# A change to a kernel

A Trainium2 kernel in raw Bass. Each change is traced through the code before it is run; then its result is given, and at the end why.

## The inputs

From the reference program:

~~~python
kernel_name = 'mk_gnn_preln_d2_gnn_r64_13ce04'
~~~

The reference program's inputs, by name, type and shape:

~~~text
x: float32 [50000, 256]
src: int32 [12500]
dst: int32 [12500]
edge_attr_64: float32 [12500, 64]
edge_weight: float32 [12500]
L0_gnn_weight: float32 [256, 256]
L1_gnn_Wq: float32 [256, 256]
L1_gnn_Wk: float32 [256, 256]
L1_gnn_Wv: float32 [256, 256]
L1_gnn_W1: float32 [64, 256]
L1_gnn_b1: float32 [256]
L1_gnn_W2: float32 [256, 8]
L1_gnn_b2: float32 [8]
L1_gnn_Wo: float32 [256, 256]
L1_gnn_bo: float32 [256]
~~~

## The kernel

This version passes the check below. Parts that the changes do not touch are left out, as marked.

~~~python
import concourse.bass as bass
import numpy as np
from concourse import mybir
from contextlib import ExitStack
N, E, D, H, FE = 50000, 12500, 256, 8, 64
HD = D // H
P = 128
J = 7
T = -(-E // P)
G = T // J
EP = T * P
GE = J * P
NC = D // P
GH = G * H
EPS = 1e-5
BIG = 1e30
PAD_DST = 65535
SKIP = 1000000.0
QUADS = [list(range(a, min(a + 4, T))) for a in range(0, T, 4)]
NQ = len(QUADS)
NP = T // 2
OCTS = [list(range(a, min(a + 8, T))) for a in range(0, T, 8)]
NO = len(OCTS)
XQ = 4
BR = 6
NB = 3
NROW = N // P
NU = NROW // BR
TAIL = N - NROW * P
def pairs_of(q):
    return [t // 2 for t in QUADS[q] if t % 2 == 0]
def pairs_to(q):
    return 0 if q < 0 else QUADS[q][-1] // 2 + 1
def tiles_to(q):
    return 0 if q < 0 else QUADS[q][-1] + 1
A_UNITS = (1, 0, 1, 0, 1)
B_UNITS = (("pool",), ("pool", "pool"), ("pool", "dve"), ("pool", "pool"))
def bulk_plan():
    plan = {}
    u = 0
    for q in range(NQ):
        for _ in range(A_UNITS[q % len(A_UNITS)]):
            plan.setdefault(("A", q), []).append((u, "dve"))
            u += 1
    for q in range(NQ):
        for e in B_UNITS[q % len(B_UNITS)]:
            if u < NU:
                plan.setdefault(("B", q), []).append((u, e))
                u += 1
    while u < NU:
        plan.setdefault(("S", 0), []).append((u, "pool"))
        u += 1
    return plan
V_BUBBLE = ((4, 1), (6, 1), (8,))
V_EXP = 8
V_SM = sum(sum(v) for v in V_BUBBLE)
PLAN = bulk_plan()
BY = {u: e for v in PLAN.values() for u, e in v}
NTH = {u: sum(1 for w in range(u) if BY[w] == BY[u]) for u in range(NU)}
def gnn_program(nc, x, dst, src, wgt, eattr, W, Wq, Wk, Wv, W1, b1, W2, b2, Wo, bo, out):
    f32 = mybir.dt.float32
    bf16 = mybir.dt.bfloat16
    i32 = mybir.dt.int32
    ALU = mybir.AluOpType
    ACT = mybir.ActivationFunctionType
    AX = mybir.AxisListType.X
    x1_d = nc.dram_tensor("x1_rows", (EP, D), f32, kind="Internal").ap()
    bias_d = nc.dram_tensor("bias_rows", (H, EP), f32, kind="Internal").ap()
    cont_d = nc.dram_tensor("cont", (EP + 1,), f32, kind="Internal").ap()
    ctx = ExitStack()
    with ctx:
        def sb(name, shape, dt=f32):
            return ctx.enter_context(nc.sbuf_tensor(name, shape, dt))
        def sem(name):
            return ctx.enter_context(nc.semaphore(name))
        def sems(name, n):
            return [sem(f"{name}_{i}") for i in range(n)]
        store = sb("store", [P, T * D])
        xr = sb("x_ring", [P, XQ * 4 * D])
        bulk = [sb(f"bulk{i}", [P, BR * D]) for i in range(NB)]
        tailb = sb("bulk_tail", [TAIL, D])
        Wsb, Wqsb, Wksb, Wvsb, Wosb = (sb(n, [P, NC, D]) for n in ("W_sb", "Wq_sb", "Wk_sb", "Wv_sb", "Wo_sb"))
        W1sb = sb("W1_sb", [P, D])
        W2sb = sb("W2_sb", [P, NC, 32])
        b1c = sb("b1_col", [P, NC])
        b2c = sb("b2_col", [P, 1])
        biasT = [sb(f"biasT{i}", [P, 2 * P]) for i in range(2)]
        bob = sb("bo_all", [P, D])
        bo3 = sb("bo_parts", [65, D], bf16)
        ones3 = sb("ones_parts", [65, P], bf16)
        ident = sb("ident", [P, P])
        identb = sb("ident_b", [T, T], bf16)
        contb = sb("cont_b", [T, P], bf16)
        endb = sb("end_b", [T, P], bf16)
        ones = sb("ones", [P, 1])
        iota1 = sb("iota1", [P, P])
        iotap = sb("iota_p", [P, 1])
        epsc = sb("eps", [P, 1])
        fcol = sb("first_col", [T, 1])
        key_step = sb("key_step", [T, P + 1])
        scol = sb("src_col", [P, T])
        wcol = sb("wgt_col", [P, T])
        sg_i = sb("src_gather", [P, T], i32)
        out_i = sb("out_scatter", [P, T], i32)
        slot_i = sb("slot_gather", [P, T], i32)
        patch_i = sb("patch_gather", [T, 1], i32)
        pm = sb("match", [P, T])
        taub = sb("tau", [P, T])
        skipc = sb("skip", [P, T])
        sc = sb("scores", [P, T, H])
        st6 = sb("st6", [P, 8, 6])
        mv = sb("mv", [P, 2, 8, 2])
        sd = sb("sd", [P, 2, 8])
        rs = sb("rs", [P, 2, 8])
        nm = sb("nm", [P, 2, 8])
        bo_r = sb("bo_rest", [P, D])
        bo_p = sb("bo_part", [P, D], bf16)
        flg = [sb(f"flags{i}", [P, 4 * P]) for i in range(2)]
        aT = [sb(f"aT{i}", [P, NC, 4 * P]) for i in range(2)]
        R = sb("stage", [P, 8960])
        col = sb("col", [GH, 4])
        carry = sb("carry", [GH, 2])
        hm = [R[:, i * D:(i + 1) * D] for i in range(8)]
# ... lines 124 to 142 left out
        S = [R[:, 3072 + i * 256:3328 + i * 256] for i in range(2)]
# ... lines 144 to 152 left out
        def slot(t):
            return store[:, t * D:(t + 1) * D]
        def region(p):
            return store[:, 2 * p * D:2 * (p + 1) * D]
        def hT(p):
            return region(p).rearrange("p (c e) -> p c e", c=NC)
        def xrow(t):
            a = (t // 4 % XQ) * 4 + t % 4
            return xr[:, a * D:(a + 1) * D]
        def xpair(p):
            a = (p // 2 % XQ) * 4 + p % 2 * 2
            return xr[:, a * D:(a + 2) * D]
        def xquad(q):
            a = q % XQ * 4
            return xr[:, a * D:(a + len(QUADS[q])) * D].rearrange("p (j d) -> p j d", d=D)
        def x1_rows(q):
            return x1_d.rearrange("(t p) d -> p t d", p=P)[:, QUADS[q][0]:QUADS[q][-1] + 1, :]
        bank = [ctx.enter_context(nc.psum_tensor(f"bank{i}", [P, 512], f32)) for i in range(8)]
        s_src, s_idx, s_w, s_wB, s_bo = (sem(n) for n in ("src_rows_in", "index_rows_in", "weights_in", "weights_late_in", "bo_in"))
# ... lines 172 to 177 left out
        st_x = sems("x1_stored", XQ)
        st_bias, s_bias = sems("bias_stored", 2), sem("bias_in")
        ef_in, sb_in = sems("ef_in", 2), sems("src_bcast_in", 2)
        var, sdr, rsr = sem("var_ready"), sem("sd_ready"), sem("rstd_ready")
        hr, hw, tA, fl, flc, sca, wA, x1r = (sem(n) for n in (
            "h_ready", "message_ready", "messages_in_psum", "flags_in_psum", "flags_ready", "scanned",
            "layer0_in_psum", "x1_ready"))
        abv, ky, km = sem("above_ready"), sem("keys_in_psum"), sem("keys_matched")
        eTp, eTs, hdp, hds, bps, bev = (sem(n) for n in (
            "eT_in_psum", "eT_ready", "hid_in_psum", "hid_ready", "bias_in_psum", "bias_ready"))
        s_slot, s_pt, s_pst = sem("slots_ready"), sem("patch_in"), sem("patch_stored")
        hs, hx, tS, cS, eP, sS, spP, cD, kP, qP, cQ, pr, rd = (sem(n) for n in (
            "hsrc_ready", "hdst_ready", "hsrcT_in_psum", "hsrcT_ready", "ends_in_psum", "spread_ready",
            "hdstT_in_psum", "hdstT_ready", "k_in_psum", "q_in_psum", "q_ready", "qk_ready", "score_ready"))
        s_flag, x_sb, x_ps, s_sm, pe_sm, act_sm, al_ps, s_al = (sem(n) for n in (
            "flags_loaded", "scores_ready", "scoresT_in_psum", "dve_softmax", "pe_softmax", "act_softmax",
            "pe_answer", "alpha_ready"))
        vP, vS, wv, tC, scc, fl2, flc2, wo, o4 = (sem(n) for n in (
            "v_in_psum", "v_ready", "weighted_v", "weighted_in_psum", "attn_scanned", "flags2_in_psum",
            "flags2_ready", "wo_in_psum", "out_rows_ready"))
        s_sc = sem("rows_scattered")
        bld, bst = sems("bulk_loaded", NB), sems("bulk_stored", NB)
        badd = {"pool": sem("bulk_added_pool"), "dve": sem("bulk_added_dve")}
        s_tail, s_tail2, s_tail3 = sem("tail_loaded"), sem("tail_added"), sem("tail_stored")
        def need(eng, s, value):
            if value > 0:
                eng.wait_ge(s, value)
        xb = x[0:NROW * P, :].rearrange("(p n) d -> p (n d)", p=P)
        ob = out[0:NROW * P, :].rearrange("(p n) d -> p (n d)", p=P)
        def load_unit(sp, u):
            if u < NU:
                need(sp, bst[u % NB], 16 * (u // NB))
                sp.dma_start(bulk[u % NB][:, :], xb[:, u * BR * D:(u + 1) * BR * D]).then_inc(bld[u % NB], 16)
        def store_unit(sp, u):
            sp.wait_ge(badd[BY[u]], NTH[u] + 1)
            sp.dma_start(ob[:, u * BR * D:(u + 1) * BR * D], bulk[u % NB][:, :]).then_inc(bst[u % NB], 16)
        def bulk_turns(sp, step):
            for u, _ in PLAN.get(step, []):
                load_unit(sp, u + NB - 1)
                store_unit(sp, u)
        def bulk_adds(eng, engine, name, step):
            for u, e in PLAN.get(step, []):
                if e == name:
                    eng.wait_ge(bld[u % NB], 16 * (u // NB + 1))
                    v = bulk[u % NB][:, :].rearrange("p (r d) -> p r d", d=D)
                    engine.tensor_tensor(v, v, bob[:, None, :].to_broadcast([P, BR, D]), ALU.add).then_inc(badd[name], 1)
        block = ctx.enter_context(nc.Block())
        @block.sync
        def _(sp):
            sp.dma_start(src_i, src.rearrange("(t p) -> t p", p=P)).then_inc(s_src, 16)
            sp.dma_start(dst_i, dst[0:EP].rearrange("(t p) -> t p", p=P)).then_inc(s_idx, 16)
            sp.dma_start(nxt_i, dst[1:EP + 1].rearrange("(t p) -> t p", p=P)).then_inc(s_idx, 16)
            sp.dma_start(w_r, wgt.rearrange("(t p) -> t p", p=P)).then_inc(s_idx, 16)
            sp.dma_start(W1sb[0:FE, :], W1).then_inc(s_w, 16)
            sp.dma_start(W1sb[FE:P, :], W1).then_inc(s_w, 16)
            sp.wait_ge(pdve, 1)
            sp.dma_start(W2sb[:, :, 0:H], W2.rearrange("(c p) n -> p c n", p=P)).then_inc(s_w, 16)
            sp.dma_start(b1c[:, :], b1.rearrange("(c p) -> p c", p=P), allow_slow_non_contiguous=True).then_inc(s_w, 16)
            for k in range(4):
                sp.dma_start(b2c[32 * k:32 * k + H, :], b2.rearrange("(n o) -> n o", o=1),
                             allow_slow_non_contiguous=True).then_inc(s_w, 16)
            sp.dma_start(Wsb[:, :, :], W.rearrange("(c p) n -> p c n", p=P)).then_inc(s_w, 16)
            sp.dma_start(bob[:, :], bo[None, :].to_broadcast([P, D])).then_inc(s_bo, 16)
            def load_ef(o):
                if o < NO:
                    n = len(OCTS[o])
                    need(sp, eTp, o - 1)
                    sp.dma_start(ef[o % 2][:, 0:n * FE].rearrange("p (j f) -> p j f", f=FE),
                                 eattr.rearrange("(t p) f -> p t f", p=P)[:, 8 * o:8 * o + n, :]).then_inc(ef_in[o % 2], 16)
            def load_src(q):
                if q < NQ:
                    n = len(QUADS[q]) * P
                    need(sp, abv, q - 1)
                    if q == 0:
                        sp.wait_ge(s_cols, 1)
                    sp.dma_start(sbc[q % 2][:, 0:n],
                                 src[4 * q * P:4 * q * P + n][None, :].to_broadcast([T, n])).then_inc(sb_in[q % 2], 16)
            load_ef(0)
            load_ef(1)
            for u in range(NB - 1):
                load_unit(sp, u)
            sp.wait_ge(s_rows, 1)
            sp.dma_start(cont_d[1:EP + 1].rearrange("(t p) -> t p", p=P), w_eq).then_inc(s_cont_d, 16)
            sp.dma_start(cont_d[0:1].rearrange("(a b) -> a b", a=1), w_zero).then_inc(s_cont_d, 16)
            sp.wait_ge(s_cont_d, 32)
            load_src(0)
            load_src(1)
            for m, sbuf in ((Wq, Wqsb), (Wk, Wksb), (Wv, Wvsb), (Wo, Wosb)):
                sp.dma_start(sbuf[:, :, :], m.rearrange("(c p) n -> p c n", p=P)).then_inc(s_wB, 16)
            def store_bias(o):
                n = len(OCTS[o]) // 4
                sp.wait_ge(bev, o + 1)
                for k in range(4):
                    r, half = k // 2, k % 2
                    rows = bias_d.rearrange("n (i r e) -> n r i e", r=2, e=P)[:, r, 4 * o + half * n:4 * o + half * n + max(n, 1), :]
                    if n or half == 0:
                        w = max(n, 1) * P
                        sp.dma_start(rows, biasT[o % 2][32 * k:32 * k + H, 0:w]
                                     .rearrange("n (i e) -> n i e", e=P)).then_inc(st_bias[o % 2], 16)
            def store_x1(q):
                sp.wait_ge(x1r, pairs_to(q))
                sp.dma_start(x1_rows(q), xquad(q)).then_inc(st_x[q % XQ], 16)
            for q in range(NQ + 1):
                if q < NQ:
                    load_src(q + 2)
                    if q % 2 == 0:
                        load_ef(q // 2 + 2)
                if q >= 1:
                    store_x1(q - 1)
                if q % 2 == 0 and q > 0:
                    store_bias(q // 2 - 1)
                bulk_turns(sp, ("A", q))
            def load_x1(q):
                if q < NQ:
                    need(sp, spP, pairs_to(q - XQ))
                    sp.dma_start(xquad(q), x1_rows(q)).then_inc(x1_in[q % 4], 16)
            store_bias(NO - 1)
            sp.wait_ge(s_pt, 16)
            sp.dma_start(x1_d.rearrange("(t p) d -> p t d", p=P)[P - 1:P, :, :].rearrange("o t d -> (o t) d"),
                         patch).then_inc(s_pst, 16)
            sp.wait_ge(s_pst, 16)
            for q in range(3):
                load_x1(q)
            for q in range(NQ):
                load_x1(q + 3)
                bulk_turns(sp, ("B", q))
                if q == 1:
                    sp.wait_ge(bps, NO)
                    sp.wait_ge(km, NP)
                    for k, flags in enumerate((f_cont, f_next)):
                        sp.dma_start(flags, cont_d[k:EP + k].rearrange("(g e) -> g e", g=G)[:, None, :]
                                     .to_broadcast([G, H, GE])).then_inc(s_flag, 16)
                    for i in range(2):
                        sp.wait_ge(st_bias[i], 16 * sum(4 if len(OCTS[o]) > 2 else 2 for o in range(i, NO, 2)))
                    sp.dma_start(bias_all, bias_d.rearrange("n (g e) -> g n e", g=G)).then_inc(s_bias, 16)
            bulk_turns(sp, ("S", 0))
            sp.dma_start(tailb[:, :], x[NROW * P:N, :]).then_inc(s_tail, 16)
            sp.wait_ge(s_tail2, 1)
            sp.dma_start(out[NROW * P:N, :], tailb[:, :]).then_inc(s_tail3, 16)
            sp.wait_ge(spP, NP)
            for q in range(NQ):
                if q == XQ - 1:
                    sp.wait_ge(s_al, 1)
                need(sp, o4, pairs_to(q - XQ))
                sp.dma_start(xquad(q), x1_rows(q)).then_inc(xc_in[q % 4], 16)
        @block.gpsimd
        def _(pool):
            nc.gpsimd.memset(ident[:, :], 0.0).then_inc(s_cst, 1)
            nc.gpsimd.memset(diff, 0.0).then_inc(s_cst, 1)
            nc.gpsimd.iota(iota_i, pattern=[[1, P]], base=1, channel_multiplier=0).then_inc(s_cst, 1)
            nc.gpsimd.iota(iotap_i, pattern=[[0, 1]], base=0, channel_multiplier=1).then_inc(s_cst, 1)
            pool.wait_ge(s_cst, 4)
            nc.gpsimd.affine_select(out=ident[:, :], in_=ident[:, :], compare_op=ALU.not_equal, fill=1.0, base=0,
                                    pattern=[[-1, P]], channel_multiplier=1).then_inc(s_cst2, 1)
            nc.gpsimd.affine_select(out=diff, in_=diff, compare_op=ALU.not_equal, fill=1.0, base=0,
                                    pattern=[[-1, T]], channel_multiplier=1).then_inc(s_cst2, 1)
            pool.wait_ge(s_cst2, 2)
            nc.gpsimd.affine_select(out=diff, in_=diff, compare_op=ALU.not_equal, fill=-1.0, base=1,
                                    pattern=[[-1, T]], channel_multiplier=1).then_inc(s_cst2, 1)
            def gather_src(q):
                if q < NQ:
                    need(pool, xs_in[q % 4], 64 * (q // 4))
                    for t in QUADS[q]:
                        pool.indirect_dma_start(slot(t), None, x, bass.IndirectOffsetOnAxis(
                            ap=sg_i[:, t:t + 1], axis=0)).then_inc(xs_in[q % 4], 16)
            def gather_dst(q):
                if q < NQ:
                    need(pool, st_x[q % XQ], 16 * (q // XQ))
                    for t in QUADS[q]:
                        pool.indirect_dma_start(xrow(t), None, x, bass.IndirectOffsetOnAxis(
                            ap=out_i[:, t:t + 1], axis=0), bounds_check=N - 1,
                            oob_is_err=False).then_inc(xd_in[q % 4], 16)
            def overlay(q):
                if q < NQ:
                    need(pool, ov_in[q % 4], 64 * (q // 4))
                    for t in QUADS[q]:
                        pool.indirect_dma_start(slot(t), None, x1_d, bass.IndirectOffsetOnAxis(
                            ap=slot_i[:, t:t + 1], axis=0), bounds_check=EP - 1,
                            oob_is_err=False).then_inc(ov_in[q % 4], 16)
            pool.wait_ge(s_sg, 1)
            gather_src(0)
            gather_src(1)
            pool.wait_ge(s_cols, 1)
            gather_dst(0)
            gather_src(2)
            gather_dst(1)
            pool.wait_ge(s_bo, 16)
            for q in range(NQ):
                gather_src(q + 3)
                gather_dst(q + 2)
            for i in range(XQ):
                pool.wait_ge(st_x[i], 16 * len(range(i, NQ, XQ)))
            pool.wait_ge(s_patch_i, 1)
            pool.indirect_dma_start(patch, None, x1_d, bass.IndirectOffsetOnAxis(
                ap=patch_i[:, 0:1], axis=0)).then_inc(s_pt, 16)
            pool.wait_ge(s_pst, 16)
            pool.wait_ge(s_slot, 1)
            overlay(0)
            overlay(1)
            overlay(2)
            for q in range(NQ):
                overlay(q + 3)
                bulk_adds(pool, nc.gpsimd, "pool", ("B", q))
            bulk_adds(pool, nc.gpsimd, "pool", ("S", 0))
            pool.wait_ge(s_tail, 16)
            nc.gpsimd.tensor_tensor(tailb[:, :], tailb[:, :], bob[0:TAIL, :], ALU.add).then_inc(s_tail2, 1)
            for i in range(NB):
                pool.wait_ge(bst[i], 16 * len(range(i, NU, NB)))
            pool.wait_ge(s_tail3, 16)
            for t in range(T):
                pool.wait_ge(o4, t // 2 + 1)
                pool.indirect_dma_start(out, bass.IndirectOffsetOnAxis(ap=out_i[:, t:t + 1], axis=0),
                                        slot(t), None, bounds_check=N - 1, oob_is_err=False).then_inc(s_sc, 16)
            pool.wait_ge(s_sc, 16 * T)
        @block.scalar
        def _(act):
            def sqrt(k, n):
                act.wait_ge(var, k + 1)
                nc.scalar.activation(sd[:, k % 2, 0:n], mv[:, k % 2, 0:n, 1], ACT.Sqrt, bias=epsc[:, :]).then_inc(sdr, 1)
            act.wait_ge(pdve, 1)
            nc.scalar.activation(sd[:, 1, 0:1], epsc[:, :], ACT.Sqrt)
            act.wait_ge(s_w, 144)
            act.wait_ge(s_cols, 1)
            def relu(q, j):
                t = QUADS[q][j]
                if j == 0:
                    act.wait_ge(rsr, q + 1)
                    need(act, tA, q - 1)
                nc.scalar.activation(hm[t % 8], slot(t), ACT.Relu, bias=nm[:, q % 2, j:j + 1],
                                     scale=rs[:, q % 2, j:j + 1]).then_inc(hr, 1)
            def weigh(q, j):
                t = QUADS[q][j]
                act.wait_ge(hr, t + 1)
                nc.scalar.activation(hm[t % 8], hm[t % 8], ACT.Copy, scale=wcol[:, t:t + 1]).then_inc(hw, 1)
            def flags(q, ready, done, free):
                n = len(QUADS[q]) * P
                act.wait_ge(ready, q + 1)
                need(act, free, q - 1)
                nc.scalar.copy(flg[q % 2][:, 0:n], bank[2][:, 0:n]).then_inc(done, 1)
            def messages(q):
                if q < NQ:
                    n = len(QUADS[q])
                    relu(q, 0)
                    for j in range(1, n):
                        relu(q, j)
                        weigh(q, j - 1)
                    weigh(q, n - 1)
            def mlp_in(o):
                n = len(OCTS[o]) // 2 * P
                act.wait_ge(eTp, o + 1)
                need(act, hdp, 4 * o)
                nc.scalar.copy(eT2[:, 0:n], bank[6][:, 0:n]).then_inc(eTs, 1)
            def mlp_hid(o, c):
                n = len(OCTS[o]) // 2 * P
                if c == 0:
                    need(act, bps, o)
                for r in range(2):
                    act.wait_ge(hdp, 4 * o + 2 * c + r + 1)
                    nc.scalar.activation(hid[:, c, r, 0:n], bank[6 + r][:, 0:n], ACT.Relu,
                                         bias=b1c[:, c:c + 1]).then_inc(hds, 1)
            def mlp_out(o):
                n = len(OCTS[o]) * P // 4
                act.wait_ge(bps, o + 1)
                need(act, st_bias[o % 2], 64 * (o // 2))
                nc.scalar.activation(biasT[o % 2][:, 0:n], bank[7][:, 0:n], ACT.Identity, bias=b2c[:, :]).then_inc(bev, 1)
            sqrt(0, len(QUADS[0]))
            messages(0)
            sqrt(1, len(QUADS[1]))
            for q in range(NQ):
                if q % 2 == 0:
                    mlp_in(q // 2)
                flags(q, fl, flc, sca)
                if q % 2 == 0 and q > 0:
                    mlp_out(q // 2 - 1)
                messages(q + 1)
                if q + 2 < NQ:
                    sqrt(q + 2, len(QUADS[q + 2]))
                mlp_hid(q // 2, q % 2)
                if q == NQ - 1 and q % 2 == 0:
                    mlp_hid(q // 2, 1)
            mlp_out(NO - 1)
            def relu_b(q, j):
                n = len(QUADS[q])
                if j == 0:
                    act.wait_ge(rsr, NQ + q + 1)
                k = (NQ + q) % 2
                t = QUADS[q][j % n]
                row, done = (slot(t), hs) if j < n else (xrow(t), hx)
                nc.scalar.activation(row, row, ACT.Relu, bias=nm[:, k, j:j + 1],
                                     scale=rs[:, k, j:j + 1]).then_inc(done, 1)
            act.wait_ge(bps, NO)
            act.wait_ge(sca, NQ)
            sqrt(NQ, 8)
            for j in range(8):
                relu_b(0, j)
            sqrt(NQ + 1, 8)
            def copy_hT(p):
                act.wait_ge(tS, p + 1)
                nc.scalar.copy(region(p), bank[p % 2][:, :]).then_inc(cS, 1)
            def copy_hd(p):
                act.wait_ge(spP, p + 1)
                need(act, qP, p - 1)
                nc.scalar.copy(hd[p % 2].rearrange("p c e -> p (c e)"), bank[2 + p % 2][:, :]).then_inc(cD, 1)
            def copy_q(p):
                act.wait_ge(qP, p + 1)
                need(act, pr, p - 1)
                nc.scalar.activation(qsb[p % 2], bank[5][:, :], ACT.Copy, scale=float(1.0 / np.sqrt(HD))).then_inc(cQ, 1)
            for q in range(NQ):
                rest = list(range(2 * len(QUADS[q + 1]))) if q + 1 < NQ else []
                half = len(rest) // 2
                for i, p in enumerate(pairs_of(q)):
                    copy_hT(p)
                    if p > 0:
                        copy_q(p - 1)
                    copy_hd(p)
                    for j in rest[i * half:(i + 1) * half]:
                        relu_b(q + 1, j)
                if q + 2 < NQ:
                    sqrt(NQ + q + 2, 2 * len(QUADS[q + 2]))
            copy_q(NP - 1)
            def copy_v(p):
                act.wait_ge(vP, p + 1)
                nc.scalar.copy(region(p), bank[6 + p % 2][:, :]).then_inc(vS, 1)
            for p in range(V_EXP):
                copy_v(p)
            act.wait_ge(act_sm, 1)
            nc.scalar.activation(ex, xs, ACT.Exp).then_inc(act_sm, 1)
            for p in range(V_EXP, V_SM):
                copy_v(p)
            for q in range(NQ):
                flags(q, fl2, flc2, scc)
                for p in range(V_SM + 2 * q, min(V_SM + 2 * q + 2, NP)):
                    copy_v(p)
        @block.vector
        def _(dve):
            marks = [0]
            def link(ins):
                marks[0] += 1
                ins.then_inc(s_sm, 1)
                dve.wait_ge(s_sm, marks[0])
            nc.vector.memset(ones[:, :], 1.0)
            nc.vector.memset(w_zero, 0.0)
            nc.vector.memset(skipc[:, :], SKIP)
            nc.vector.memset(W2sb[:, :, :], 0.0)
            nc.vector.memset(b2c[:, :], 0.0)
            nc.vector.memset(bo3[:, :], 0.0)
            nc.vector.memset(ones3[:, :], 1.0)
# ... lines 525 to 574 left out
            nc.vector.tensor_tensor(res[:, 0:T - 1], res[:, 0:T - 1], base[:, 0:T - 1], ALU.add).then_inc(s_colr, 1)
            def stats(k, rows, lo, last):
                for i, (s, v, r) in enumerate(rows):
                    dve.wait_ge(s, v)
                    ins = nc.vector.bn_stats(st6[:, lo + i, :], r)
                if last:
                    link(ins)
                    need(dve, rsr, k - 1)
                    for i in range(lo + len(rows)):
                        ins = nc.vector.bn_aggr(mv[:, k % 2, i, :], st6[:, i, :])
                    ins.then_inc(var, 1)
            def rstd(k, n):
                dve.wait_ge(sdr, k + 1)
                link(nc.vector.reciprocal(rs[:, k % 2, 0:n], sd[:, k % 2, 0:n]))
                nc.vector.scalar_tensor_tensor(nm[:, k % 2, 0:n], mv[:, k % 2, 0:n, 0], -1.0, rs[:, k % 2, 0:n],
                                               ALU.mult, ALU.mult).then_inc(rsr, 1)
            def landed(q):
                return 64 * (q // 4) + 16 * len(QUADS[q])
            def stats_a(q):
                stats(q, [(xs_in[q % 4], landed(q), slot(t)) for t in QUADS[q]], 0, True)
            def rstd_a(q):
                need(dve, hr, tiles_to(q - 2))
                rstd(q, len(QUADS[q]))
            def nodes_above(q):
                n = len(QUADS[q]) * P
                dve.wait_ge(sb_in[q % 2], 16 * (q // 2 + 1))
                need(dve, ky, pairs_to(q - 2))
                nc.vector.tensor_scalar(above[q % 2][:, 0:n], sbc[q % 2][:, 0:n], fcol[:, :], None,
                                        ALU.is_ge).then_inc(abv, 1)
            def scan_quad(q, in_ps, flags_in, free, done):
                n = len(QUADS[q]) * P
                dve.wait_ge(in_ps, q + 1)
                dve.wait_ge(flags_in, q + 1)
                need(dve, free, pairs_to(q - 2))
                need(dve, done, q)
                for c in range(NC):
                    first = 0.0 if q == 0 else aT[(q - 1) % 2][:, c, 4 * P - 1:4 * P]
                    ins = nc.vector.tensor_tensor_scan(aT[q % 2][:, c, 0:n], flg[q % 2][:, 0:n], bank[c][:, 0:n],
                                                       first, ALU.mult, ALU.add)
                ins.then_inc(done, 1)
            def add_x(p):
                q = p // 2
                dve.wait_ge(wA, p + 1)
                dve.wait_ge(xd_in[q % 4], landed(q))
                nc.vector.scalar_tensor_tensor(xpair(p), bank[3 + p % 2][:, :], 0.0, xpair(p),
                                               ALU.max, ALU.add).then_inc(x1r, 1)
            def match(p):
                dve.wait_ge(ky, p + 1)
                for j in range(2):
                    t = 2 * p + j
                    keys = bank[5][:, j * (P + 1):j * (P + 1) + P]
                    nc.vector.scalar_tensor_tensor(keys, keys, scol[:, t:t + 1], iota1[:, :], ALU.is_equal, ALU.mult,
                                                   accum_out=pm[:, t:t + 1])
                nc.vector.tensor_copy(taub[:, 2 * p:2 * p + 2], bank[5][:, 0:2 * (P + 1)]
                                      .rearrange("p (j k) -> p j k", k=P + 1)[:, :, P]).then_inc(km, 1)
# ... lines 630 to 638 left out
            for q in range(NQ):
                scan_quad(q, tA, flc, wA, sca)
                if q + 2 < NQ:
                    stats_a(q + 2)
                pair_x = pairs_of(q - 1) if q > 0 else []
                pair_m = pairs_of(q)
                for i in range(2):
# ... lines 646 to 666 left out
            nc.vector.tensor_copy(bo3[64:65, :], bo_r[64:65, :]).then_inc(s_bo3, 1)
            def stats_b(q, half):
                n = len(QUADS[q])
                rows = ([(ov_in[q % 4], landed(q), slot(t)) for t in QUADS[q]] if half == 0 else
                        [(x1_in[q % 4], 16 * (q // 4 + 1), xrow(t)) for t in QUADS[q]])
                stats(NQ + q, rows, half * n, half == 1)
            def rstd_b(q):
                if q < 2:
                    dve.wait_ge(hr, tiles_to(NQ + q - 2))
                else:
                    dve.wait_ge(hx, tiles_to(q - 2))
                rstd(NQ + q, 2 * len(QUADS[q]))
            def spread_matrix(p):
                if p < NP:
                    dve.wait_ge(eP, p + 1)
                    need(dve, spP, p - 1)
                    nc.vector.tensor_scalar(S[p % 2], bank[6][:, 0:2 * P], iotap[:, :], None,
                                            ALU.is_equal).then_inc(sS, 1)
            def multiply(p):
                if p >= 0:
                    dve.wait_ge(kP, p + 1)
                    dve.wait_ge(cQ, p + 1)
                    need(dve, rd, p - 1)
                    nc.vector.tensor_tensor(prod[p % 2], bank[4 + 3 * (p % 2)][:, :], qsb[p % 2], ALU.mult).then_inc(pr, 1)
            def reduce_heads(p):
                if p >= 0:
                    dve.wait_ge(pr, p + 1)
                    heads = prod[p % 2].rearrange("p (j n e) -> p j n e", j=2, e=HD)
                    g, j = 2 * p // J, 2 * p % J
                    if j < J - 1:
                        ins = nc.vector.tensor_reduce(sc4[:, j:j + 2, g, :], heads, AX, ALU.add)
                    else:
                        nc.vector.tensor_reduce(sc4[:, j, g, :], heads[:, 0, :, :], AX, ALU.add)
                        ins = nc.vector.tensor_reduce(sc4[:, 0, g + 1, :], heads[:, 1, :, :], AX, ALU.add)
                    ins.then_inc(rd, 1)
# ... lines 702 to 734 left out
            def both_scans(values, is_max):
                flags = (neg_cont, neg_next) if is_max else (f_cont, f_next)
                o0, o1, init = (ALU.add, ALU.max, -BIG) if is_max else (ALU.mult, ALU.add, 0.0)
                def scans(first_f, first_b):
                    nc.vector.tensor_tensor_scan(fwd, flags[0], values, first_f, o0, o1)
                    link(nc.vector.tensor_tensor_scan(bwd[:, ::-1], flags[1][:, ::-1], values[:, ::-1], first_b, o0, o1))
# ... lines 741 to 745 left out
                for i in range(4):
                    v = bank[2][0:1, i * GH:(i + 1) * GH].rearrange("o (g n) -> o n g", n=H)
                    v = v[:, :, ::-1] if i % 2 else v
                    ins = nc.vector.tensor_copy(lin_in[:, i, :].rearrange("o (n g) -> o n g", n=H), v)
                link(ins)
# ... lines 751 to 757 left out
                for i in range(2):
                    v = lin_carry[:, i, :].rearrange("o (g n) -> o n g", n=H)
                    v = v[:, :, ::-1] if i else v
                    ins = nc.vector.tensor_copy(v[:, :, 1:G], lin_out[:, i, :].rearrange("o (n g) -> o n g", n=H)[:, :, 0:G - 1])
                ins.then_inc(pe_sm, 1)
# ... lines 763 to 765 left out
            both_scans(xs, True)
            link(nc.vector.tensor_tensor(total, fwd, bwd, ALU.max))
            nc.vector.tensor_tensor(xs, xs, total, ALU.subtract).then_inc(act_sm, 1)
            dve.wait_ge(act_sm, 2)
# ... lines 770 to 779 left out
            def weigh(q):
                if q < NQ:
                    for p in pairs_of(q):
                        dve.wait_ge(vS, p + 1)
                        v = region(p).rearrange("p (m e) -> p m e", e=HD)
                        a = al[:, 2 * p:2 * p + 2, :].rearrange("p t n -> p (t n)")[:, :, None].to_broadcast([P, 2 * H, HD])
                        nc.vector.tensor_tensor(v, v, a, ALU.mult).then_inc(wv, 1)
            def add_x1(p):
                q = p // 2
                dve.wait_ge(wo, p + 1)
                dve.wait_ge(xc_in[q % 4], 16 * (q // 4 + 1))
                nc.vector.tensor_tensor(region(p), bank[3 + p % 2][:, :], xpair(p), ALU.add).then_inc(o4, 1)
            weigh(0)
            for q in range(NQ):
                scan_quad(q, tC, flc2, wo, scc)
                weigh(q + 1)
                for p in pairs_of(q - 1) if q > 0 else []:
                    add_x1(p)
            for p in pairs_of(NQ - 1):
                add_x1(p)
        @block.tensor
        def _(pe):
            def mm(o, lhsT, rhs, start=True, stop=True):
                return nc.tensor.matmul(o, lhsT, rhs, start=start, stop=stop)
            def transpose(o, i):
                n = i.shape[0]
                return nc.tensor.transpose(o, i, ident[0:n, 0:n])
            def spread_row(table, t, o):
                return mm(o, identb[:, t:t + 1].to_broadcast([T, P]), table[:, :])
            pe.wait_ge(s_cst2, 3)
            pe.wait_ge(s_srcf, 1)
            transpose(bank[4][:, 0:T], w_src).then_inc(s_tr, 1)
            pe.wait_ge(s_idx, 48)
            pe.wait_ge(s_rows, 1)
            transpose(bank[5][:, T:2 * T], w_r).then_inc(s_tr, 1)
            transpose(bank[5][:, 2 * T:3 * T], w_fin).then_inc(s_tr, 1)
            mm(bank[6][0:T, 0:P], diff, w_key).then_inc(s_tr, 1)
            mm(bank[6][0:T, P:P + 1], diff, w_eq[:, P - 1:P]).then_inc(s_tr, 1)
            mm(bank[7][0:1, 0:T], w_end[:, 0:1], ident[0:T, 0:T]).then_inc(s_run, 1)
            mm(bank[7][0:1, T:2 * T], w_eq[:, P - 1:P], ident[0:T, 0:T]).then_inc(s_run, 1)
            pe.wait_ge(s_colr, 1)
            mm(bank[3][0:T, 0:1], res_row, ones[0:1, 0:1]).then_inc(s_runT, 1)
            pe.wait_ge(s_cols, 1)
            pe.wait_ge(s_w, 144)
            pe.wait_ge(s_patch_i, 1)
            def flags(q, read_out, done):
                need(pe, read_out, q)
                for j, t in enumerate(QUADS[q]):
                    ins = spread_row(contb, t, bank[2][:, j * P:(j + 1) * P])
                ins.then_inc(done, 1)
            def flip(q, row, ready, per, scanned, done):
                need(pe, scanned, q)
                for j, t in enumerate(QUADS[q]):
                    pe.wait_ge(ready, t // per + 1)
                    for c in range(NC):
                        ins = transpose(bank[c][:, j * P:(j + 1) * P], row(t)[:, c * P:(c + 1) * P])
                ins.then_inc(done, 1)
            def layer0(p):
                q = p // 2
                pe.wait_ge(sca, q + 1)
                need(pe, x1r, p - 1)
                for j in range(2):
                    e = (p % 2 * 2 + j) * P
                    for c in range(NC):
                        ins = mm(bank[3 + p % 2][:, j * D:(j + 1) * D], aT[q % 2][:, c, e:e + P], Wsb[:, c, :],
                                 start=(c == 0), stop=(c == NC - 1))
                ins.then_inc(wA, 1)
            def keys(p):
                q = p // 2
                pe.wait_ge(abv, q + 1)
                need(pe, km, p)
                for j in range(2):
                    e = (p % 2 * 2 + j) * P
                    ins = mm(bank[5][:, j * (P + 1):(j + 1) * (P + 1)], above[q % 2][:, e:e + P], key_step[:, :])
                ins.then_inc(ky, 1)
            def mlp_flip(o):
                pe.wait_ge(ef_in[o % 2], 16 * (o // 2 + 1))
                need(pe, hds, 4 * o)
                for i in range(len(OCTS[o]) // 2):
                    ins = transpose(bank[6][:, i * P:(i + 1) * P], ef[o % 2][:, 2 * i * FE:2 * (i + 1) * FE])
                ins.then_inc(eTp, 1)
            def mlp_first(o, c):
                n = len(OCTS[o]) // 2 * P
                pe.wait_ge(eTs, o + 1)
                for r in range(2):
                    if c == 1:
                        pe.wait_ge(hds, 4 * o + r + 1)
                    elif r == 1:
                        need(pe, bev, o)
                    mm(bank[6 + r][:, 0:n], W1sb[r * FE:(r + 1) * FE, c * P:(c + 1) * P],
                       eT2[r * FE:(r + 1) * FE, 0:n]).then_inc(hdp, 1)
            def mlp_second(o):
                n = len(OCTS[o]) * P // 4
                pe.wait_ge(hds, 4 * o + 4)
                for c in range(NC):
                    for k in range(4):
                        r, half = k // 2, k % 2
                        ins = nc.tensor.matmul(bank[7][32 * k:32 * (k + 1), 0:n], W2sb[:, c, :],
                                               hid[:, c, r, half * n:(half + 1) * n], start=(c == 0), stop=(c == NC - 1))
                ins.then_inc(bps, 1)
            flags(0, flc, fl)
            for q in range(NQ):
                if q % 2 == 0:
                    mlp_flip(q // 2)
                flip(q, lambda t: hm[t % 8], hw, 1, sca, tA)
                if q + 1 < NQ:
                    flags(q + 1, flc, fl)
                pair_w = pairs_of(q - 1) if q > 0 else []
                pair_k = pairs_of(q)
                for i in range(2):
                    if i < len(pair_w):
                        layer0(pair_w[i])
                    if i < len(pair_k):
                        keys(pair_k[i])
                mlp_first(q // 2, q % 2)
                if q == NQ - 1 and q % 2 == 0:
                    mlp_first(q // 2, 1)
                if q % 2 == 1 or q == NQ - 1:
                    mlp_second(q // 2)
            for p in pairs_of(NQ - 1):
                layer0(p)
            def run_ends(p):
                if p < NP:
                    need(pe, sS, p)
                    for j in range(2):
                        ins = spread_row(endb, 2 * p + j, bank[6][:, j * P:(j + 1) * P])
                    ins.then_inc(eP, 1)
            def flip_src(p):
                pe.wait_ge(hs, 2 * p + 2)
                need(pe, cS, p - 1)
                for j in range(2):
                    for c in range(NC):
                        ins = transpose(bank[p % 2][:, c * 2 * P + j * P:c * 2 * P + (j + 1) * P],
                                        slot(2 * p + j)[:, c * P:(c + 1) * P])
                ins.then_inc(tS, 1)
            def spread_dst(p):
                pe.wait_ge(hx, 2 * p + 2)
                pe.wait_ge(sS, p + 1)
                need(pe, cD, p - 1)
                for j in range(2):
                    for c in range(NC):
                        ins = mm(bank[2 + p % 2][:, c * 2 * P + j * P:c * 2 * P + (j + 1) * P],
                                 xrow(2 * p + j)[:, c * P:(c + 1) * P], S[p % 2][:, j * P:(j + 1) * P])
                ins.then_inc(spP, 1)
            def project(o, lhs, w, done):
                for j in range(2):
                    for c in range(NC):
                        ins = mm(o[:, j * D:(j + 1) * D], lhs[:, c, j * P:(j + 1) * P], w[:, c, :],
                                 start=(c == 0), stop=(c == NC - 1))
                ins.then_inc(done, 1)
            def k_and_q(p):
                if p >= 0:
                    pe.wait_ge(cS, p + 1)
                    need(pe, pr, p - 1)
                    project(bank[4 + 3 * (p % 2)], hT(p), Wksb, kP)
                    pe.wait_ge(cD, p + 1)
                    need(pe, cQ, p)
                    project(bank[5], hd[p % 2], Wqsb, qP)
            pe.wait_ge(hds, 4 * NO)
            pe.wait_ge(flc, NQ)
            run_ends(0)
            pe.wait_ge(bev, NO)
            pe.wait_ge(km, NP)
            pe.wait_ge(x1r, NP)
            pe.wait_ge(s_wB, 64)
            for p in range(NP):
                run_ends(p + 1)
                flip_src(p)
                spread_dst(p)
                k_and_q(p - 1)
            k_and_q(NP - 1)
            def values(p):
                need(pe, vS, p - 1)
                project(bank[6 + p % 2], hT(p), Wvsb, vP)
            pe.wait_ge(rd, NP)
            pe.wait_ge(cS, NP)
            for j in range(J):
                ins = transpose(bank[j // 4][0:GH, (j % 4) * P:(j % 4 + 1) * P],
                                sc4[:, j, :, :].rearrange("p g n -> p (g n)"))
                if j in (3, J - 1):
                    ins.then_inc(x_ps, 1)
            pe.wait_ge(cD, NP)
# ... lines 962 to 982 left out
            def output(p):
                q = p // 2
                pe.wait_ge(scc, q + 1)
                need(pe, o4, p - 1)
                o = bank[3 + p % 2]
                for j in range(2):
                    e = (p % 2 * 2 + j) * P
                    for c in range(NC):
                        mm(o[:, j * D:(j + 1) * D], aT[q % 2][:, c, e:e + P], Wosb[:, c, :], start=(c == 0), stop=False)
                    ins = mm(o[:, j * D:(j + 1) * D], ones3[:, :], bo3[:, :], start=False)
                ins.then_inc(wo, 1)
            pe.wait_ge(s_bo3, 1)
            flags(0, flc2, fl2)
            for q in range(NQ):
                flip(q, slot, wv, 2, scc, tC)
                if q + 1 < NQ:
                    flags(q + 1, flc2, fl2)
                for p in pairs_of(q - 1) if q > 0 else []:
                    output(p)
                for p in range(V_SM + 2 * q, min(V_SM + 2 * q + 2, NP)):
# ... lines 1003 to 1005 left out
def kernel(**inputs):
# ... lines 1007 to 1026 left out
    args = [nc.dram_tensor(k, v.shape, _mybir.dt.from_np(v.dtype), kind="ExternalInput").ap() for k, v in arrays.items()]
    out = nc.dram_tensor("out_x", (N, D), _mybir.dt.float32, kind="ExternalOutput").ap()
    gnn_program(nc, *args, out)
    r = _run(nc, [arrays], core_ids=[0])
    return r.results[0]["out_x"]
~~~

## The check

Each version is built for the chip and then run in the instruction-level simulator with its race detector on. The run must end, and the outputs must be finite and agree with the reference within bounds. A version can fail by a data race, a semaphore race, a deadlock, NaN or inf, wrong values, a read of memory that it has not written, or a refusal by the build. The simulator fills memory that was never written with NaN and refuses most reads of bytes that still belong to an earlier tile. The race detector takes semaphore waits and drains, with what follows from them, as order. Queue order serves between TensorE's matmuls and transposes, except in the row-tile case below; on another engine it does not order a compute instruction's write after an earlier compute instruction's read, whatever the distance. It also counts as data races, when nothing orders them, two engines on one PSUM bank and 32-partition quadrant, reads included; two matmuls from different row tiles of one tiling mode into one bank and quadrant; and two Pool instructions in which different Q7 cores both read or both write the same 16 partitions, the cores being counted from each operand's start partition. A wait on an engine's compute instruction covers its earlier compute instructions. Most reads of SBUF or PSUM bytes last written under another tensor's name are refused, padding included.

## Change 1, to the kernel above

~~~diff
--- before.py
+++ after.py
@@ -35,6 +35,10 @@
     return 0 if q < 0 else QUADS[q][-1] + 1
 A_UNITS = (1, 0, 1, 0, 1)
 B_UNITS = (("pool",), ("pool", "pool"), ("pool", "dve"), ("pool", "pool"))
+def halves(o):
+    return [(r, i) for r in range(2) for i in range(2 if len(OCTS[o]) > 2 else 1)]
+def half_width(o):
+    return max(len(OCTS[o]) // 4, 1) * P
 def bulk_plan():
     plan = {}
     u = 0
@@ -265,15 +269,12 @@
             for m, sbuf in ((Wq, Wqsb), (Wk, Wksb), (Wv, Wvsb), (Wo, Wosb)):
                 sp.dma_start(sbuf[:, :, :], m.rearrange("(c p) n -> p c n", p=P)).then_inc(s_wB, 16)
             def store_bias(o):
-                n = len(OCTS[o]) // 4
-                sp.wait_ge(bev, o + 1)
-                for k in range(4):
-                    r, half = k // 2, k % 2
-                    rows = bias_d.rearrange("n (i r e) -> n r i e", r=2, e=P)[:, r, 4 * o + half * n:4 * o + half * n + max(n, 1), :]
-                    if n or half == 0:
-                        w = max(n, 1) * P
-                        sp.dma_start(rows, biasT[o % 2][32 * k:32 * k + H, 0:w]
-                                     .rearrange("n (i e) -> n i e", e=P)).then_inc(st_bias[o % 2], 16)
+                n = half_width(o) // P
+                for r, half in halves(o):
+                    k = 2 * r + half
+                    rows = bias_d.rearrange("n (i r e) -> n r i e", r=2, e=P)[:, r, 4 * o + half * n:4 * o + (half + 1) * n, :]
+                    sp.dma_start(rows, biasT[o % 2][32 * k:32 * k + H, 0:n * P]
+                                 .rearrange("n (i e) -> n i e", e=P)).then_inc(st_bias[o % 2], 16)
             def store_x1(q):
                 sp.wait_ge(x1r, pairs_to(q))
                 sp.dma_start(x1_rows(q), xquad(q)).then_inc(st_x[q % XQ], 16)
@@ -436,7 +437,7 @@
                     nc.scalar.activation(hid[:, c, r, 0:n], bank[6 + r][:, 0:n], ACT.Relu,
                                          bias=b1c[:, c:c + 1]).then_inc(hds, 1)
             def mlp_out(o):
-                n = len(OCTS[o]) * P // 4
+                n = half_width(o)
                 act.wait_ge(bps, o + 1)
                 need(act, st_bias[o % 2], 64 * (o // 2))
                 nc.scalar.activation(biasT[o % 2][:, 0:n], bank[7][:, 0:n], ACT.Identity, bias=b2c[:, :]).then_inc(bev, 1)
@@ -869,11 +870,11 @@
                     mm(bank[6 + r][:, 0:n], W1sb[r * FE:(r + 1) * FE, c * P:(c + 1) * P],
                        eT2[r * FE:(r + 1) * FE, 0:n]).then_inc(hdp, 1)
             def mlp_second(o):
-                n = len(OCTS[o]) * P // 4
+                n = half_width(o)
                 pe.wait_ge(hds, 4 * o + 4)
                 for c in range(NC):
-                    for k in range(4):
-                        r, half = k // 2, k % 2
+                    for r, half in halves(o):
+                        k = 2 * r + half
                         ins = nc.tensor.matmul(bank[7][32 * k:32 * (k + 1), 0:n], W2sb[:, c, :],
                                                hid[:, c, r, half * n:(half + 1) * n], start=(c == 0), stop=(c == NC - 1))
                 ins.then_inc(bps, 1)
~~~

### Trace

1. The hunks in order.
 - Two helpers are added. `halves(o)` gives (r, i) pairs and `half_width(o)` gives a column count.
 - `store_bias`: rewritten over `halves(o)`. It touches `bias_d`, `biasT[o % 2]` and `st_bias[o % 2]`, and the line `sp.wait_ge(bev, o + 1)` is gone.
 - `mlp_out`: the width `n` becomes `half_width(o)`. It touches `biasT`, bank 7 and `bev`.
 - `mlp_second`: the width and the loop set change. It touches bank 7, `W2sb`, `hid` and `bps`.

2. Constants. T = 98, so QUADS has 24 groups of four and one of two, and NQ = 25. OCTS has 12 groups of eight and one of two, so NO = 13 and NP = 49. For o = 0..11, `halves` gives (0,0),(0,1),(1,0),(1,1) and `half_width` = 2·128 = 256. The old `8*P//4` was also 256. For o = 12, `halves` gives (0,0),(1,0) and `half_width` = 1·128 = 128, where the old width was 64.

3. Does the last group stay in bounds in `mlp_second`? `mlp_hid(12, c)` writes `hid[:, c, r, 0:n]` with n = 2//2·128 = 128. The matmuls read `hid[:, c, r, 0:128]` for half = 0. The columns match and every one is written, after `pe.wait_ge(hds, 52)`. The outputs are bank 7 partitions 0:32 (k = 0) and 64:96 (k = 2), columns 0:128, inside one bank. The old code put columns 64:128 of the half in quadrants 1 and 3, while the old store took columns 0:128 of k = 0 and 2 only. The new layout gives the store exactly what it reads.

4. Does `mlp_out(12)` read unwritten PSUM? It reads `bank[7][:, 0:128]` on all partitions. Quadrants 1 and 3 are not written by `mlp_second(12)`, but `mlp_first(12, c)` with r = 1 wrote `bank[7][:, 0:128]` on all 128 partitions. The values are finite leftovers and their rows are never stored. The start flags of the four column groups act per bank and quadrant, as the Trainium skill's PSUM page states. The c = 0, c = 1 pair of each quadrant therefore accumulates correctly, even interleaved with other quadrants.

5. Store slices and counts. For o = 3, half = 1, the DRAM slice is i = 12+2 .. 12+4 and the source is 256 columns seen as (2, 128). For o = 12, half = 0, it is i = 48..49, one row of 128, and the array has 49 such rows. The increments are 4·16 per full group and 2·16 for the last. The later wait counts `4 if len(OCTS[o]) > 2 else 2`, giving 6·4+2 = 26 for parity 0 and 24 for parity 1. Both agree. The reuse wait in `mlp_out`, `need(act, st_bias[o % 2], 64 * (o // 2))`, is 384 for o = 12, after six full groups. It closes write-after-read against earlier stores only as long as group o's own stores, which raise the same semaphore, come after it.

6. The removed wait. The writer is ScalarE: `nc.scalar.activation(biasT[o % 2][:, 0:n], ...).then_inc(bev, 1)`. The reader is the DMA issued from `sp`. Does some other wait on `sp` imply `bev >= o + 1`? The last group is taken first. Before `store_bias(12)`, `sp` passes `store_x1(24)` with `sp.wait_ge(x1r, 49)`, and the bulk turns, which wait on `badd` and `bst`. x1r = 49 comes from VectorE's `add_x(48)`, which waits `wA >= 49`, hence PE's `layer0(48)`. In PE order that lies after `mlp_second(12)` and after `mlp_first(12, c)`, whose `need(pe, bev, o)` asks only for bev ≥ 12, meaning `mlp_out(11)`. ScalarE's `mlp_out(12)` starts once bps ≥ 13, which `mlp_second(12)` posts. PE never waits for bev = 13 before `layer0(48)`; the wait `pe.wait_ge(bev, NO)` sits after it.

7. Could VectorE have seen a later ScalarE instruction before `add_x(48)`? Its scan of quad 24 waits flc ≥ 25, which is ScalarE's `flags(24)`, ahead of `mlp_out(12)` in ScalarE's order. The next ScalarE work after `mlp_out(12)` is `sqrt(NQ, 8)`, and its consumer `rstd_b` is defined only after the first-pass loop. Part of VectorE's loop body is left out, but no later ScalarE completion has a use there for the last quad. So `mlp_out(12)`'s write of `biasT[0]` and the two stores of group 12 have no edge between them.

8. A middle trip, q = 8, `store_bias(3)`. `store_x1(7)` waits x1r ≥ 16. PE's `layer0(15)` is issued in its loop 8, before `mlp_first(4, 0)` where bev ≥ 4 is needed, so PE gives nothing. VectorE's scan of quad 8 covers `flags(8)`, directly before `mlp_out(3)`. An `rstd_a(10)` ahead of `add_x` would wait on a sqrt issued after `mlp_out(3)`, but its place is in left-out lines. `load_ef(6)` waits eTp ≥ 5, which needs only `mlp_hid(3, 1)`. For q = 2, the first trip, the shape is the same: if unordered, the store could even take `biasT[0]` before its first write.

9. Does the final use repair anything? `sp` later waits on `st_bias` and then loads `bias_all`. That orders the loads after the stores, not the stores after ScalarE. `pe.wait_ge(bev, NO)` is on another engine, after the DMA may already have been issued.

10. Weighing. The width and loop changes hold, and the last group's layout is sound. The deleted `sp.wait_ge(bev, o + 1)` leaves the DMA's read of `biasT` concurrent with ScalarE's write: certain on the printed lines for group 12, probable for the earlier ones. Stale or NaN bytes would be a timing consequence of the same gap. The counts are consistent, so no hang is expected. The forecast is that the race detector reports a data race on `biasT`.

Verdict before the run: it fails with a data race (chance of passing: 4 in 100).

### Result

The version failed with a data race.

~~~text
RaceCondition: Single-core race (core 0)
READ(biasT0) without proper synchronization with prior op WRITE(biasT0) which is Activation instruction #39, but this READ is only synchronized with Activation instructions through #38. The current op is SDMA packets on HWDGE queue of SP (qSPDynamicHW) engines 0,1,2,3,4,5,6,7 (#35 on engine 0).
Prior Instruction I-2149 : ACT Activation wait:S[bias_in_psum]>=1 out=[dt.float32@biasT0_set:[[256, 128], [1, 256]]] in=[dt.float32@bank7_set:[[512, 128], [1, 256]], dt.float32@b2_col_set:[[1, 128], [1, 1]], 1, 0] func=ActivationFunctionType.Identity  update:S[bias_ready]++1
Current Instruction I-99 :  SP DMACopy out=[dt.float32@bias_rows_set:[[12544, 8], [256, 2], [1, 128]]] in=[dt.float32@biasT0_set:[[256, 8], [128, 2], [1, 128]]] queue=qSPDynamicHW mode=Copy oob_is_err=True cce_op=AluOpType.bypass single_packet=False ant_dge_precooked=True  update:S[bias_stored_0]+=16
~~~

## Trying a fix

Step 6 found this fault. The message's WRITE of biasT0, Activation #39, is `mlp_out(0)`, waiting for bias_in_psum at 1; the READ by SP's DMACopy is the first store of `store_bias(0)`, covered only through #38. The repair must supply bev at o + 1 before any store of group o.

~~~diff
--- before.py
+++ after.py
@@ -271,4 +271,5 @@
             def store_bias(o):
                 n = half_width(o) // P
+                sp.wait_ge(bev, o + 1)
                 for r, half in halves(o):
                     k = 2 * r + half
~~~

`mlp_out(o)` posts the count o + 1 on bev, so every store of group o now follows its ScalarE write. `halves` and `half_width` stay. The wait stood at this place before the change, so no new cycle is expected. What remains is the last group: quadrants 1 and 3 of bank 7 are read as leftovers of `mlp_first(12, c)`, written and finite, and never stored. The store counts stay 26 and 24, so a pass is likely. Chance of passing: 93 in 100.

The patched version passed the check.

The run confirms that the wait on `bev` closes the race and that the new widths and loops pass with it; the patched version was not run on a chip. It cures the fault. The stores of group o again start after `mlp_out(o)`, so the only thing given up is the change's removal of that wait.

## Why change 1 failed

The deciding rule is in the check: the race detector takes semaphore waits and drains, with what follows from them, as order, and a DMA's read needs such order after the write. Before the change, `sp.wait_ge(bev, o + 1)` supplied it. The increment sits on the activation itself, and the Trainium skill's PSUM page says such updates fire on completion.

A chip is exposed too, since the skill's architecture overview calls unsynced concurrent access a real hazard; the store could send stale or unwritten bias to `bias_d` (not run).

The trace in hindsight. The forecast was right. Step 6 decided it by asking what else on SP could imply `bev`; step 8 carried it to the middle and first trips. Step 8 left open whether the unseen place of `rstd_a` orders earlier groups; the message settles it for group 0, where the order stops one activation short of the write. The race on group 12, called certain, is not named by the message and was not run separately. The patched version passes with the new widths and loops, which agrees with steps 3 to 5 as far as the simulator goes. The kernel before the change passed too, although its `store_bias(12)` stored columns 64:128 that its `mlp_out(12)` had not written, so a pass alone is weak evidence for the width of the last group.

To carry over. When a rewritten DMA store loses a semaphore wait, check whether the issuing queue's remaining waits, directly or through other engines, reach the producer compute instruction or a later compute instruction on its engine, since an order that ends one instruction earlier on that engine does not cover it.
